# Transformer block: causal ALiBi attention, layer norms, ternary gated feed-forward

A Trainium2 kernel in raw Bass, and a series of changes to it. Each change is traced through the code, then its result is given.

The kernel runs eight batches through attention, a first layer norm, a gated feed-forward with ternary weights and a second layer norm. `order_of_steps` gives one step list that every engine walks: a `FIRST` body, a `Fori` loop from 1 to 7 that overlaps batch `it` with the tail of batch `prev`, and a `LAST` body. PE fills four rotating PSUM banks (`ring`), two banks for row maxima and two accumulators; ACT and DVE drain them, Pool does bf16 and fp16 remainders, masking and `rstd`, and SP issues all DMAs. Queries and keys are split into three bf16 parts and pass through a DRAM scratch into `q_stack` and `k_stack`, beside constant rows for the ALiBi bias and the mask. Counting semaphores order the engines; apart from the fixed setup waits, their thresholds have the form `batch * per_batch + k` and grow from batch to batch.

## The inputs

The reference program's inputs, by name, type and shape:

~~~text
L0_attn_x: float32 [8, 512, 256]
L0_attn_Wqkv: float32 [256, 768]
L0_attn_bqkv: float32 [768]
L0_attn_Wo: float32 [256, 256]
L0_attn_bo: float32 [256]
L0_ffn_W_up: float32 [1024, 256]
L0_ffn_W_gate: float32 [1024, 256]
L0_ffn_W_down: float32 [256, 1024]
~~~

## The kernel

This version passes the check below.

~~~python
from contextlib import ExitStack
import numpy as np
import concourse.bass as bass
from concourse import mybir
F32 = mybir.dt.float32
F16 = mybir.dt.float16
BF16 = mybir.dt.bfloat16
U16 = mybir.dt.uint16
ALU = mybir.AluOpType
ACT = mybir.ActivationFunctionType
AX_X = mybir.AxisListType.X
P = 128
BATCH, SEQ, HID = 8, 512, 256
HEADS = 16
DH = HID // HEADS
EXPERT = 1024
TT = SEQ // P
FT = HID // P
ET = EXPERT // P
QUADS = HEADS // 4
QK_TILES = 2 * FT
LN_EPS = 1e-5
QUANT_EPS = 1e-8
MASKED = -1e30
HIDDEN_SCALE = 0.25
PARTS_Q = [0, 0, 0, 1, 1, 2]
PARTS_K = [0, 1, 2, 0, 1, 0]
DATA_ROWS = DH * len(PARTS_Q)
MAX_ROW = 112
CONST_ROWS = P - DATA_ROWS
GROUP = 40
RING = 4
EXP_UNITS = 10
MAX_UNITS = 11
def max_unit(n):
    if n == 0:
        return [0, 1, 2, 3], 0
    if n < 3:
        return [2 * (n - 1), 2 * (n - 1) + 1], 1
    return ([n - 3], 2) if n < 7 else ([n - 7], 3)
def exp_unit(n):
    pair, k = divmod(n, 5)
    if k == 4:
        return [(2 * pair, 2, 0), (2 * pair + 1, 2, 256)]
    head = 2 * pair + k // 2
    return [(head, 0, 0)] if k % 2 == 0 else [(head, 3, 0), (head, 1, 128)]
def piece(head, key_tile):
    for n in range(EXP_UNITS):
        for h, j, col in exp_unit(n):
            if (h, j) == (head, key_tile):
                return n, col
def spread(main, *others):
    keyed = [((i + 0.5) / len(main), 0, i, s) for i, s in enumerate(main)]
    for o, (steps, lo, hi) in enumerate(others):
        keyed += [(lo + (hi - lo) * (i + 0.5) / len(steps), o + 1, i, s) for i, s in enumerate(steps)]
    return [s for *_, s in sorted(keyed, key=lambda x: x[:3])]
def order_of_steps(now, before):
    def if_now(*s):
        return list(s) if now else []
    def if_before(*s):
        return list(s) if before else []
    steps = if_now(("load_x",)) + if_before(("load_res",))
    steps += if_now(("tx", 0), ("tx", 1))
    steps += if_before(*[("pv", 3, j) for j in range(TT)])
    steps += if_now(("qk", 0), ("qk", 1), ("part2", 0), ("stack_write", 0))
    steps += if_before(("nt", 3))
    steps += if_now(("qk", 2), ("part2", 1), ("stack_write", 1), ("stack_read", 0), ("qk", 3))
    steps += if_before(("at", 0), ("at", 1))
    steps += if_now(("part2", 2), ("stack_write", 2), ("v", 0))
    steps += if_before(*[("wo", t) for t in range(TT)])
    steps += if_now(("part2", 3), ("stack_write", 3), ("stack_read", 1))
    steps += if_before(("ln1",))
    steps += if_now(("v", 1))
    steps += if_before(("x1t", 0), ("x1t", 1))
    maxima = [[("max", g, n) for n in range(MAX_UNITS)] + [("mt", g)] for g in range(QUADS)]
    ffn = []
    for m in range(ET + 2):
        if m < ET:
            ffn += [("up", m)]
        if 1 <= m <= ET:
            ffn += [("hidden_hi", m - 1)]
        if m < ET:
            ffn += [("gate", m)]
        if m >= 2:
            ffn += [("down", m - 2)]
    ffn += [("fin", t) for t in range(TT)] + [("ln2",)]
    if before and now:
        steps += spread(ffn, (maxima[0] + maxima[1], 0.35, 1.0))
        steps.append(("store",))
    elif before:
        steps += ffn + [("store",)]
    elif now:
        steps += maxima[0] + [("abs_sums",)] + maxima[1]
    if not now:
        return steps
    for g in range(QUADS):
        exps = [("exp", g, n) for n in range(EXP_UNITS)]
        others = []
        if g:
            others += [([("pv", g - 1, j) for j in range(TT)], 0.25, 0.75), ([("nt", g - 1)], 0.9, 1.0)]
        if g + 2 < QUADS:
            others.append((maxima[g + 2], 0.0, 1.0))
        if g == 2 and not before:
            others.append(([("wsum",), ("ternary", 0), ("ternary", 1), ("ternary", 2)], 0.3, 1.0))
        steps += spread(exps, *others)
    return steps
RING_STEPS = ("tx", "qk", "v", "at", "wo", "x1t", "up", "gate", "mt", "nt", "exp", "wsum")
FIRST, LOOP, LAST = (order_of_steps(True, False), order_of_steps(True, True), order_of_steps(False, True))
RING_FIRST, RING_LOOP = (sum(s[0] in RING_STEPS for s in steps) for steps in (FIRST, LOOP))
assert RING_LOOP % RING == 0
def block_kernel(nc, x, w_qkv, b_qkv, b_qkv_cols, w_o, b_o, w_up_t, w_gate_t, w_down_t, k_const, q_const, out, scratch):
    ctx = ExitStack()
    with ctx:
        def sb(name, shape, dt):
            return ctx.enter_context(nc.sbuf_tensor(name, shape, dt))
        def sem(name):
            return ctx.enter_context(nc.semaphore(name))
        wqkv = sb("wqkv", [P, FT, 3 * HID], F32)
        wo = sb("wo_w", [P, FT, HID], F32)
        tern_up = sb("tern_up", [P, FT, EXPERT], F16)
        tern_gate = sb("tern_gate", [P, FT, EXPERT], F16)
        tern_down = sb("tern_down", [P, ET, HID], F16)
        bias_cols = sb("bias_cols", [P, 3 * FT], F32)
        bias_v = sb("bias_v", [P, 2, HID], F32)
        bias_o = sb("bias_o", [P, HID], F32)
        ident = sb("ident", [P, P], F32)
        ident_bf = sb("ident_bf", [P, P], BF16)
        causal = sb("causal", [P, P], BF16)
        ones = sb("ones", [P, P], F32)
        half_neg = sb("half_neg", [P, TT], F32)
        abs_sums = sb("abs_sums", [P, 3], F32)
        scales = sb("scales", [P, 3], F32)
        thresholds = sb("thresholds", [P, 3], F32)
        neg_thresholds = sb("neg_thresholds", [P, 3], F32)
        tanh_scale = sb("tanh_scale", [P, 1], F32)
        ffn_scale = sb("ffn_scale", [P, 1], F32)
        xin = sb("xin", [P, TT, HID], F32)
        x_t = sb("x_t", [P, FT, SEQ], F32)
        qk_rest = sb("qk_rest", [P, QK_TILES, SEQ], F32)
        qk_parts = sb("qk_parts", [P, QK_TILES, 3, SEQ], BF16)
        q_stack = sb("q_stack", [P, HEADS, SEQ], BF16)
        k_stack = sb("k_stack", [P, HEADS, SEQ], BF16)
        neg_max = sb("neg_max", [P, QUADS, P], F32)
        max_parts = sb("max_parts", [P, QUADS, 2, P], BF16)
        probs = sb("probs", [P, 2, EXP_UNITS, SEQ], F32)
        v_ones = sb("v_ones", [P, TT, HEADS, 32], F32)
        pv_t = sb("pv_t", [P, 2, SEQ], F32)
        inv_sum = sb("inv_sum", [P, 2, TT * 4, 1], F32)
        attn = sb("attn", [P, TT, HID], F32)
        attn_t = sb("attn_t", [P, FT, SEQ], F32)
        res = sb("res", [P, TT, HID], F32)
        z = sb("z", [P, TT, HID], F32)
        stats = sb("stats", [P, TT, 6], F32)
        mean_var = sb("mean_var", [P, TT, 2], F32)
        var_eps = sb("var_eps", [P, TT], F32)
        rstd = sb("rstd", [P, TT], F32)
        x1 = sb("x1", [P, TT, HID], F32)
        x1_hi = sb("x1_hi", [P, FT, SEQ], F16)
        x1_lo = sb("x1_lo", [P, FT, SEQ], F16)
        gating = sb("gating", [P, 4, SEQ], F32)
        hidden = sb("hidden", [P, 2, SEQ], F32)
        hidden_hi = sb("hidden_hi", [P, ET, SEQ], F16)
        hidden_lo = sb("hidden_lo", [P, ET, SEQ], F16)
        y = sb("y", [P, TT, HID], F32)
        stage_up = gating[:, :, :].rearrange("p a b -> p (a b)")
        stage_gate = hidden_hi[:, :, :].rearrange("p a b -> p (a b)").bitcast(F32)
        stage_down = hidden_lo[:, :, :].rearrange("p a b -> p (a b)").bitcast(F32)
        ring = [ctx.enter_context(nc.psum_tensor(f"ring{i}", [P, 512], F32)) for i in range(RING)]
        max_bank = [ctx.enter_context(nc.psum_tensor(f"max_bank{i}", [P, 512], F32)) for i in range(2)]
        acc = [ctx.enter_context(nc.psum_tensor(f"acc{i}", [P, 512], F32)) for i in range(2)]
        ring_filled = [sem(f"ring_filled{i}") for i in range(RING)]
        ring_drained = [sem(f"ring_drained{i}") for i in range(RING)]
        max_filled = [sem(f"max_filled{i}") for i in range(2)]
        max_drained = [sem(f"max_drained{i}") for i in range(2)]
        acc_filled = [sem(f"acc_filled{i}") for i in range(2)]
        acc_drained = [sem(f"acc_drained{i}") for i in range(2)]
        weights_in = [sem(f"weights_in{i}") for i in range(4)]
        dve_passed, pool_passed, sp_passed = sem("dve_passed"), sem("pool_passed"), sem("sp_passed")
        consts_set = sem("consts_set")
        dve_consts = sem("dve_consts")
        pool_step = sem("pool_step")
        q_bias_scaled = sem("q_bias_scaled")
        abs_summed = sem("abs_summed")
        quant_step = sem("quant_step")
        ternary_done = sem("ternary_done")
        x_in = sem("x_in")
        res_in = sem("res_in")
        res_biased = sem("res_biased")
        qk_rest_done = sem("qk_rest_done")
        qk_mid_done = sem("qk_mid_done")
        qk_split = sem("qk_split")
        parts_written = [sem(f"parts_written{t}") for t in range(QK_TILES)]
        stack_in = [sem(f"stack_in{i}") for i in range(FT)]
        max_hi_done = sem("max_hi_done")
        max_in = [sem(f"max_in{g}") for g in range(QUADS)]
        masked = sem("masked")
        inverted = sem("inverted")
        z_done = sem("z_done")
        stats_done = sem("stats_done")
        moments_done = sem("moments_done")
        var_done = sem("var_done")
        rstd_done = sem("rstd_done")
        x1_done = sem("x1_done")
        x1_hi_done = sem("x1_hi_done")
        tanh_done = sem("tanh_done")
        hidden_hi_done = sem("hidden_hi_done")
        hidden_split = sem("hidden_split")
        y_done = sem("y_done")
        y_stored = sem("y_stored")
        STACK_DMAS = 16 * (len(PARTS_Q) + len(PARTS_K))
        MAX_DMAS = 16 * 2
        def at_least(eng, semaphore, per_batch, batch, k):
            if isinstance(batch, int) and per_batch * batch + k == 0:
                return
            eng.wait_ge(semaphore, batch * per_batch + k)
        class Ring:
            def __init__(self, steps, it):
                self.it = it
                self.at = {s: n for n, s in enumerate(s for s in steps if s[0] in RING_STEPS)}
            def slot(self, step):
                if isinstance(self.it, int) and self.it == 0:
                    return self.at[step] % RING
                return (RING_FIRST + self.at[step]) % RING
            def bank(self, step):
                return ring[self.slot(step)]
            def fills(self, step):
                if isinstance(self.it, int) and self.it == 0:
                    return self.at[step] // RING
                return self.it * (RING_LOOP // RING) + (
                    (RING_FIRST + self.at[step]) // RING - RING_LOOP // RING)
            def wait_free(self, eng, step):
                n = self.fills(step)
                if not (isinstance(n, int) and n == 0):
                    eng.wait_ge(ring_drained[self.slot(step)], n)
            def wait_filled(self, eng, step):
                eng.wait_ge(ring_filled[self.slot(step)], self.fills(step) + 1)
            def wait_drained(self, eng, step):
                eng.wait_ge(ring_drained[self.slot(step)], self.fills(step) + 1)
            def filled(self, instruction, step):
                instruction.then_inc(ring_filled[self.slot(step)], 1)
            def drained(self, instruction, step):
                instruction.then_inc(ring_drained[self.slot(step)], 1)
        def max_at(g, n):
            u = g * MAX_UNITS + n
            return u % 2, u // 2
        MAX_PER_BANK = QUADS * MAX_UNITS // 2
        def iterations(eng, body):
            body(FIRST, 0)
            with eng.Fori(1, BATCH) as it:
                body(LOOP, it)
            body(LAST, BATCH)
        block = ctx.enter_context(nc.Block())
        @block.sync
        def _(sp):
            sp.dma_start(wqkv[:, :, :], w_qkv.rearrange("(t p) n -> p t n", p=P)).then_inc(weights_in[0], 16)
            sp.dma_start(bias_cols[:, :], b_qkv_cols).then_inc(weights_in[0], 16)
            for i in range(2):
                sp.dma_start(bias_v[:, i, :], b_qkv[2 * HID:3 * HID].unsqueeze(0).broadcast_to([P, HID])).then_inc(weights_in[0], 16)
            sp.dma_start(bias_o[:, :], b_o.unsqueeze(0).broadcast_to([P, HID])).then_inc(weights_in[1], 16)
            sp.dma_start(wo[:, :, :], w_o.rearrange("(t p) n -> p t n", p=P)).then_inc(weights_in[1], 16)
            sp.dma_start(k_stack[DATA_ROWS:P, :, :].bitcast(U16), k_const).then_inc(weights_in[2], 16)
            sp.dma_start(q_stack[DATA_ROWS:P, :, :].bitcast(U16),
                         q_const.unsqueeze(1).broadcast_to([CONST_ROWS, HEADS, SEQ])).then_inc(weights_in[2], 16)
            def sp_at_least(semaphore, per_batch, batch, k):
                at_least(sp, semaphore, per_batch, batch, k)
                sp.sem_inc(sp_passed, 1)
            def body(steps, it):
                rg = Ring(steps, it)
                prev = it - 1
                for step in steps:
                    kind = step[0]
                    if kind == "load_x":
                        sp_at_least(qk_split, QK_TILES, it, 0)
                        sp.dma_start(xin[:, :, :], x[it].rearrange("(t p) d -> p t d", p=P)).then_inc(x_in, 16)
                        if isinstance(it, int) and it == 0:
                            sp.dma_start(stage_up, w_up_t.rearrange("(t p) n -> p t n", p=P)).then_inc(weights_in[3], 16)
                            sp.dma_start(stage_gate, w_gate_t.rearrange("(t p) n -> p t n", p=P)).then_inc(weights_in[3], 16)
                            sp.dma_start(stage_down, w_down_t.rearrange("(t p) n -> p t n", p=P)).then_inc(weights_in[3], 16)
                    elif kind == "load_res":
                        sp_at_least(var_done, 2, prev, 0)
                        sp.dma_start(res[:, :, :], x[prev].rearrange("(t p) d -> p t d", p=P)).then_inc(res_in, 16)
                    elif kind == "stack_write":
                        t = step[1]
                        sp_at_least(qk_split, QK_TILES, it, t + 1)
                        sp_at_least(stack_in[t // 2], STACK_DMAS, it, 0)
                        sp.dma_start(scratch[t].rearrange("s p n -> p s n"), qk_parts[:, t, :, :]).then_inc(parts_written[t], 16)
                    elif kind == "stack_read":
                        half = step[1]
                        for t, stack, parts in ((2 * half, q_stack, PARTS_Q), (2 * half + 1, k_stack, PARTS_K)):
                            sp_at_least(parts_written[t], 16, it, 16)
                            sp_at_least(masked, 2 * QUADS, it, 0)
                            for r, part in enumerate(parts):
                                sp.dma_start(
                                    stack[DH * r:DH * (r + 1), HEADS // 2 * half:HEADS // 2 * (half + 1), :],
                                    scratch[t, part].rearrange("(h d) n -> d h n", d=DH),
                                ).then_inc(stack_in[half], 16)
                    elif kind == "mt":
                        g = step[1]
                        rg.wait_drained(sp, step)
                        sp.sem_inc(sp_passed, 1)
                        for part in range(2):
                            sp.dma_start(
                                q_stack[MAX_ROW + part:MAX_ROW + part + 1, 4 * g:4 * g + 4, :],
                                max_parts[0:4 * TT, g, part, :],
                            ).then_inc(max_in[g], 16)
                    elif kind == "store":
                        sp_at_least(y_done, TT, prev, TT)
                        sp.dma_start(out[prev].rearrange("(t p) d -> p t d", p=P), y[:, :, :]).then_inc(y_stored, 16)
            iterations(sp, body)
            sp.wait_ge(y_stored, 16 * BATCH)
            for t in range(QK_TILES):
                sp.wait_ge(parts_written[t], 16 * BATCH)
        @block.tensor
        def _(pe):
            def body(steps, it):
                rg = Ring(steps, it)
                prev = it - 1
                first = isinstance(it, int) and it == 0
                for step in steps:
                    kind = step[0]
                    if kind in RING_STEPS:
                        rg.wait_free(pe, step)
                        bank = rg.bank(step)
                    if kind == "tx":
                        f = step[1]
                        if f == 0:
                            at_least(pe, x_in, 16, it, 16)
                            if first:
                                pe.wait_ge(consts_set, 1)
                        for t in range(TT):
                            mm = pe.transpose(bank[:, P * t:P * (t + 1)], xin[:, t, P * f:P * (f + 1)], ident[:, :])
                        rg.filled(mm, step)
                    elif kind == "qk":
                        t = step[1]
                        if t == 0:
                            rg.wait_drained(pe, ("tx", 0))
                            rg.wait_drained(pe, ("tx", 1))
                            if first:
                                pe.wait_ge(weights_in[0], 64)
                        col = HID * (t % 2) + P * (t // 2)
                        for f in range(FT):
                            mm = pe.matmul(bank[:, :], wqkv[:, f, col:col + P], x_t[:, f, :], start=(f == 0), stop=(f == FT - 1))
                        rg.filled(mm, step)
                    elif kind == "v":
                        for i in range(2):
                            t = 2 * step[1] + i
                            for f in range(FT):
                                mm = pe.matmul(bank[:, HID * i:HID * (i + 1)], x_t[:, f, P * t:P * (t + 1)],
                                               wqkv[:, f, 2 * HID:3 * HID], start=(f == 0), stop=(f == FT - 1))
                        rg.filled(mm, step)
                    elif kind == "max":
                        _, g, n = step
                        k, use = max_at(g, n)
                        if n == 0 and g % 2 == 0:
                            at_least(pe, stack_in[g // 2], STACK_DMAS, it, STACK_DMAS)
                            if first:
                                pe.wait_ge(weights_in[2], 32)
                        at_least(pe, max_drained[k], MAX_PER_BANK, it, use)
                        heads, tile = max_unit(n)
                        width = P * (tile + 1)
                        for i, h in enumerate(heads):
                            o = max_bank[k][:, width * i:width * (i + 1)]
                            pe.matmul(o, q_stack[0:MAX_ROW, 4 * g + h, P * tile:P * (tile + 1)],
                                      k_stack[0:MAX_ROW, 4 * g + h, 0:width], start=True, stop=False)
                            mm = pe.matmul(o[:, width - P:width], ident_bf[:, :], causal[:, :], start=False, stop=True)
                        mm.then_inc(max_filled[k], 1)
                    elif kind == "mt":
                        g = step[1]
                        if first and g == 0:
                            pe.wait_ge(dve_consts, 1)
                        for n in (MAX_UNITS - 2, MAX_UNITS - 1):
                            k, use = max_at(g, n)
                            at_least(pe, max_drained[k], MAX_PER_BANK, it, use + 1)
                        rg.filled(pe.transpose(bank[:, 0:P], neg_max[:, g, :], ident[:, :]), step)
                    elif kind == "exp":
                        _, g, n = step
                        if n == 0:
                            at_least(pe, max_in[g], MAX_DMAS, it, MAX_DMAS)
                        for h, j, col in exp_unit(n):
                            mm = pe.matmul(bank[:, col:col + SEQ - P * j], k_stack[:, 4 * g + h, P * j:P * (j + 1)],
                                           q_stack[:, 4 * g + h, P * j:SEQ], start=True, stop=True)
                        rg.filled(mm, step)
                    elif kind == "pv":
                        _, g, j = step
                        batch = prev if g == 3 else it
                        if j == 0:
                            at_least(pe, masked, 2 * QUADS, batch, 2 * (g + 1))
                            at_least(pe, acc_drained[g % 2], 3, batch, g // 2)
                            if g == 0:
                                rg.wait_drained(pe, ("v", 0))
                                rg.wait_drained(pe, ("v", 1))
                        for h in range(4):
                            n, col = piece(h, j)
                            mm = pe.matmul(acc[g % 2][32 * h:32 * (h + 1), P * j:SEQ], v_ones[:, j, 4 * g + h, :],
                                           probs[:, g % 2, n, col:col + SEQ - P * j], start=(j == 0), stop=(j == TT - 1))
                        if j == TT - 1:
                            mm.then_inc(acc_filled[g % 2], 1)
                    elif kind == "nt":
                        g = step[1]
                        batch = prev if g == 3 else it
                        at_least(pe, acc_drained[g % 2], 3, batch, g // 2 + 1)
                        for t in range(TT):
                            mm = pe.transpose(bank[:, P * t:P * (t + 1)], pv_t[:, g % 2, P * t:P * (t + 1)], ident[:, :])
                        rg.filled(mm, step)
                    elif kind == "at":
                        f = step[1]
                        if f == 0:
                            rg.wait_drained(pe, ("nt", 3))
                        for t in range(TT):
                            mm = pe.transpose(bank[:, P * t:P * (t + 1)], attn[:, t, P * f:P * (f + 1)], ident[:, :])
                        rg.filled(mm, step)
                    elif kind == "wo":
                        t = step[1]
                        if t == 0:
                            rg.wait_drained(pe, ("at", 0))
                            rg.wait_drained(pe, ("at", 1))
                            pe.wait_ge(weights_in[1], 32)
                        for f in range(FT):
                            mm = pe.matmul(bank[:, 0:HID], attn_t[:, f, P * t:P * (t + 1)], wo[:, f, :],
                                           start=(f == 0), stop=(f == FT - 1))
                        rg.filled(mm, step)
                    elif kind == "x1t":
                        f = step[1]
                        if f == 0:
                            at_least(pe, x1_done, TT, prev, TT)
                        for t in range(TT):
                            mm = pe.transpose(bank[:, P * t:P * (t + 1)], x1[:, t, P * f:P * (f + 1)], ident[:, :])
                        rg.filled(mm, step)
                    elif kind in ("up", "gate"):
                        m = step[1]
                        if step == ("up", 0):
                            rg.wait_drained(pe, ("x1t", 0))
                            rg.wait_drained(pe, ("x1t", 1))
                            pe.wait_ge(ternary_done, 3)
                        w = tern_up if kind == "up" else tern_gate
                        for f in range(FT):
                            for part in (x1_hi, x1_lo):
                                mm = pe.matmul(bank[:, :], w[:, f, P * m:P * (m + 1)], part[:, f, :],
                                               start=(f == 0 and part is x1_hi), stop=(f == FT - 1 and part is x1_lo))
                        rg.filled(mm, step)
                    elif kind == "down":
                        m = step[1]
                        if m == 0:
                            for k in range(2):
                                at_least(pe, acc_drained[k], 3, prev, 2)
                        at_least(pe, hidden_split, ET, prev, m + 1)
                        for t in range(TT):
                            for part in (hidden_hi, hidden_lo):
                                mm = pe.matmul(acc[t // 2][:, HID * (t % 2):HID * (t % 2 + 1)], part[:, m, P * t:P * (t + 1)],
                                               tern_down[:, m, :], start=(m == 0 and part is hidden_hi and t % 2 == 0),
                                               stop=(m == ET - 1 and part is hidden_lo), skip_group_check=True)
                            if m == ET - 1 and t % 2 == 1:
                                mm.then_inc(acc_filled[t // 2], 1)
                    elif kind == "wsum":
                        pe.wait_ge(abs_summed, 3)
                        pe.wait_ge(dve_consts, 1)
                        rg.filled(pe.matmul(bank[:, 0:3], ones[:, :], abs_sums[:, :], start=True, stop=True), step)
            iterations(pe, body)
        @block.scalar
        def _(act):
            def body(steps, it):
                rg = Ring(steps, it)
                prev = it - 1
                first = isinstance(it, int) and it == 0
                for step in steps:
                    kind = step[0]
                    if kind == "tx":
                        rg.wait_filled(act, step)
                        rg.drained(act.activation(x_t[:, step[1], :], rg.bank(step)[:, :], ACT.Copy), step)
                    elif kind == "qk":
                        t = step[1]
                        if first and t == 0:
                            act.wait_ge(q_bias_scaled, 1)
                        scale = DH ** -0.5 if t % 2 == 0 else 1.0
                        bias = bias_cols[:, FT * (t % 2) + t // 2:FT * (t % 2) + t // 2 + 1]
                        at_least(act, qk_split, QK_TILES, it, 0)
                        at_least(act, parts_written[t], 16, it, 0)
                        rg.wait_filled(act, step)
                        act.activation(qk_rest[:, t, :], rg.bank(step)[:, :], ACT.Identity, bias=bias, scale=scale)
                        rg.drained(act.activation(qk_parts[:, t, 0, :], rg.bank(step)[:, :], ACT.Identity, bias=bias,
                                                  scale=scale), step)
                    elif kind == "exp":
                        _, g, n = step
                        if n == 0:
                            at_least(act, acc_filled[g % 2], 3, it, g // 2)
                        rg.wait_filled(act, step)
                        rg.drained(act.activation(probs[:, g % 2, n, :], rg.bank(step)[:, :], ACT.Exp), step)
                    elif kind == "pv" and step[2] == TT - 1:
                        g = step[1]
                        batch = prev if g == 3 else it
                        at_least(act, acc_filled[g % 2], 3, batch, g // 2 + 1)
                        act.activation(pv_t[:, g % 2, :], acc[g % 2][:, :], ACT.Copy).then_inc(acc_drained[g % 2], 1)
                    elif kind == "at":
                        rg.wait_filled(act, step)
                        rg.drained(act.activation(attn_t[:, step[1], :], rg.bank(step)[:, :], ACT.Copy), step)
                    elif kind == "x1t":
                        rg.wait_filled(act, step)
                        act.activation(x1_hi[:, step[1], :], rg.bank(step)[:, :], ACT.Copy).then_inc(x1_hi_done, 1)
                    elif kind == "up":
                        m = step[1]
                        if m >= 2:
                            rg.wait_drained(act, ("up", m - 2))
                        rg.wait_filled(act, step)
                        act.activation(gating[:, m % 2, :], rg.bank(step)[:, :], ACT.Tanh,
                                       scale=tanh_scale[:, 0:1]).then_inc(tanh_done, 1)
                    elif kind == "hidden_hi":
                        m = step[1]
                        rg.wait_drained(act, ("gate", m))
                        act.activation(hidden_hi[:, m, :], hidden[:, m % 2, :], ACT.Copy).then_inc(hidden_hi_done, 1)
            iterations(act, body)
        @block.vector
        def _(dve):
            dve.memset(ones[:, :], 1.0)
            dve.memset(half_neg[:, :], -0.5)
            dve.memset(neg_max[:, :, :], 0.0)
            dve.memset(v_ones[:, :, :, :], 1.0).then_inc(dve_consts, 1)
            dve.wait_ge(dve_consts, 1)
            dve.wait_ge(weights_in[0], 64)
            dve.tensor_scalar(bias_cols[:, 0:FT], bias_cols[:, 0:FT], DH ** -0.5, None, ALU.mult).then_inc(q_bias_scaled, 1)
            def normalise(batch, which, target, done):
                at_least(dve, rstd_done, 2, batch, which + 1)
                for t in range(TT):
                    dve.tensor_scalar(target[:, t, :], z[:, t, :], mean_var[:, t, 0:1], rstd[:, t:t + 1],
                                      ALU.subtract, ALU.mult).then_inc(done, 1)
            def variances(batch, which):
                at_least(dve, moments_done, 2 * TT, batch, (which + 1) * TT)
                dve.tensor_scalar(var_eps[:, :], mean_var[:, :, 1], LN_EPS, None, ALU.add).then_inc(var_done, 1)
            def body(steps, it):
                rg = Ring(steps, it)
                prev = it - 1
                first = isinstance(it, int) and it == 0
                for step in steps:
                    kind = step[0]
                    if kind == "part2":
                        t = step[1]
                        at_least(dve, qk_rest_done, QK_TILES, it, t + 1)
                        dve.tensor_copy(qk_parts[:, t, 1, :], qk_rest[:, t, :]).then_inc(qk_mid_done, 1)
                    elif kind == "v":
                        u = step[1]
                        if first and u == 0:
                            dve.wait_ge(dve_consts, 1)
                        rg.wait_filled(dve, step)
                        rg.drained(dve.tensor_tensor(
                            v_ones[:, 2 * u:2 * u + 2, :, 0:DH].rearrange("p t h d -> p (t h) d"),
                            rg.bank(step)[:, :].rearrange("p (s d) -> p s d", d=DH),
                            bias_v[:, :, :].rearrange("p t (h d) -> p (t h) d", d=DH), ALU.add), step)
                    elif kind == "max":
                        _, g, n = step
                        k, use = max_at(g, n)
                        heads, tile = max_unit(n)
                        width = P * (tile + 1)
                        at_least(dve, max_filled[k], MAX_PER_BANK, it, use + 1)
                        first_col = 4 * heads[0] + tile
                        dve.tensor_reduce(
                            neg_max[:, g, first_col:first_col + 4 * (len(heads) - 1) + 1:4],
                            max_bank[k][:, 0:width * len(heads)].rearrange("p (h j) -> p h j", j=width),
                            AX_X, ALU.max, negate=True).then_inc(max_drained[k], 1)
                    elif kind == "mt":
                        g = step[1]
                        at_least(dve, max_in[g], MAX_DMAS, it, 0)
                        rg.wait_filled(dve, step)
                        m_t = rg.bank(step)[0:4 * TT, 0:P]
                        dve.tensor_copy(max_parts[0:4 * TT, g, 0, :], m_t).then_inc(max_hi_done, 1)
                        at_least(dve, max_hi_done, QUADS, it, g + 1)
                        rg.drained(dve.tensor_tensor(max_parts[0:4 * TT, g, 1, :], m_t, max_parts[0:4 * TT, g, 0, :],
                                                     ALU.subtract), step)
                    elif kind == "nt":
                        g = step[1]
                        batch = prev if g == 3 else it
                        rg.wait_filled(dve, step)
                        heads = rg.bank(step)[:, :].rearrange("p (s c) -> p s c", c=32)
                        dve.reciprocal(inv_sum[:, g % 2, :, :], heads[:, :, DH:DH + 1]).then_inc(inverted, 1)
                        at_least(dve, inverted, QUADS, batch, g + 1)
                        rg.drained(dve.tensor_tensor(
                            attn[:, :, 4 * DH * g:4 * DH * (g + 1)].rearrange("p t (h d) -> p t h d", d=DH),
                            heads[:, :, 0:DH].rearrange("p (t h) d -> p t h d", t=TT),
                            inv_sum[:, g % 2, :, :].rearrange("p (t h) o -> p t h o", t=TT).broadcast_to([P, TT, 4, DH]),
                            ALU.mult), step)
                    elif kind == "wo":
                        t = step[1]
                        if t == 0:
                            at_least(dve, res_biased, 1, prev, 1)
                        rg.wait_filled(dve, step)
                        rg.drained(dve.tensor_tensor(z[:, t, :], rg.bank(step)[:, 0:HID], res[:, t, :], ALU.add), step)
                        rg.wait_drained(dve, step)
                        dve.bn_stats(stats[:, t, :], z[:, t, :]).then_inc(stats_done, 1)
                        at_least(dve, stats_done, TT + 2, prev, t + 1)
                        dve.sem_inc(dve_passed, 1)
                        dve.bn_aggr(mean_var[:, t, :], stats[:, t, :]).then_inc(moments_done, 1)
                        if t == TT - 1:
                            variances(prev, 0)
                    elif kind == "ln1":
                        normalise(prev, 0, x1, x1_done)
                    elif kind == "x1t":
                        f = step[1]
                        at_least(dve, x1_hi_done, FT, prev, f + 1)
                        rg.drained(dve.tensor_tensor(x1_lo[:, f, :], rg.bank(step)[:, :], x1_hi[:, f, :], ALU.subtract), step)
                    elif kind == "up":
                        m = step[1]
                        at_least(dve, tanh_done, ET, prev, m + 1)
                        rg.drained(dve.scalar_tensor_tensor(
                            out=gating[:, 2 + m % 2, :], in0=gating[:, m % 2, :], scalar=1.0, in1=rg.bank(step)[:, :],
                            op0=ALU.add, op1=ALU.mult), step)
                    elif kind == "gate":
                        m = step[1]
                        if m >= 2:
                            at_least(dve, hidden_split, ET, prev, m - 1)
                        rg.wait_filled(dve, step)
                        rg.wait_drained(dve, ("up", m))
                        rg.drained(dve.scalar_tensor_tensor(
                            out=hidden[:, m % 2, :], in0=gating[:, 2 + m % 2, :], scalar=HIDDEN_SCALE,
                            in1=rg.bank(step)[:, :], op0=ALU.mult, op1=ALU.mult), step)
                    elif kind == "fin":
                        t = step[1]
                        if t % 2 == 0:
                            at_least(dve, acc_filled[t // 2], 3, prev, 3)
                        dve.scalar_tensor_tensor(
                            out=z[:, t, :], in0=acc[t // 2][:, HID * (t % 2):HID * (t % 2 + 1)], scalar=ffn_scale[:, 0:1],
                            in1=x1[:, t, :], op0=ALU.mult, op1=ALU.add).then_inc(z_done, 1)
                        at_least(dve, z_done, TT, prev, t + 1)
                        ins = dve.bn_stats(stats[:, t, :], z[:, t, :])
                        if t % 2 == 0:
                            ins.then_inc(stats_done, 1)
                            at_least(dve, stats_done, TT + 2, prev, TT + t // 2 + 1)
                        else:
                            ins.then_inc(acc_drained[t // 2], 1)
                            at_least(dve, acc_drained[t // 2], 3, prev, 3)
                        dve.sem_inc(dve_passed, 1)
                        dve.bn_aggr(mean_var[:, t, :], stats[:, t, :]).then_inc(moments_done, 1)
                        if t == TT - 1:
                            variances(prev, 1)
                    elif kind == "ln2":
                        at_least(dve, y_stored, 16, prev, 0)
                        normalise(prev, 1, y, y_done)
                    elif kind == "abs_sums":
                        dve.wait_ge(weights_in[3], 48)
                        for i, w in enumerate((stage_up, stage_gate, stage_down)):
                            dve.tensor_reduce(abs_sums[:, i:i + 1], w, AX_X, ALU.add,
                                              apply_absolute_value=True).then_inc(abs_summed, 1)
                    elif kind == "wsum":
                        rg.wait_filled(dve, step)
                        rg.drained(dve.tensor_scalar(scales[:, :], rg.bank(step)[:, 0:3], 1.0 / (EXPERT * HID), QUANT_EPS,
                                                     ALU.mult, ALU.add), step)
                        rg.wait_drained(dve, step)
                        dve.tensor_scalar(thresholds[:, :], scales[:, :], 0.5, None, ALU.mult).then_inc(quant_step, 1)
                        dve.tensor_scalar(neg_thresholds[:, :], scales[:, :], -0.5, None, ALU.mult).then_inc(quant_step, 1)
                        dve.tensor_scalar(tanh_scale[:, :], scales[:, 0:1], 0.5, None, ALU.mult).then_inc(quant_step, 1)
                        dve.tensor_scalar(ffn_scale[:, :], scales[:, 1:2], scales[:, 2:3], 1.0 / HIDDEN_SCALE,
                                          ALU.mult, ALU.mult).then_inc(quant_step, 1)
                        dve.wait_ge(quant_step, 4)
                        dve.tensor_tensor(ffn_scale[:, :], ffn_scale[:, :], tanh_scale[:, :], ALU.mult).then_inc(quant_step, 1)
                    elif kind == "ternary":
                        i = step[1]
                        w = (stage_up, stage_gate, stage_down)[i]
                        t = (tern_up, tern_gate, tern_down)[i][:, :, :].rearrange("p a b -> p (a b)")
                        dve.tensor_scalar(t, w, neg_thresholds[:, i:i + 1], None, ALU.is_lt).then_inc(quant_step, 1)
                        dve.wait_ge(quant_step, 6 + i)
                        dve.scalar_tensor_tensor(out=t, in0=w, scalar=thresholds[:, i:i + 1], in1=t,
                                                 op0=ALU.is_gt, op1=ALU.subtract).then_inc(ternary_done, 1)
            iterations(dve, body)
        @block.gpsimd
        def _(pool):
            pool.memset(ident[:, :], 0.0).then_inc(pool_step, 1)
            pool.memset(causal[:, :], 0.0).then_inc(pool_step, 1)
            pool.wait_ge(pool_step, 2)
            pool.affine_select(out=ident[:, :], in_=ident[:, :], compare_op=ALU.not_equal, fill=1.0, base=0,
                               pattern=[[-1, P]], channel_multiplier=1).then_inc(pool_step, 1)
            pool.affine_select(out=causal[:, :], in_=causal[:, :], compare_op=ALU.is_ge, fill=MASKED, base=0,
                               pattern=[[-1, P]], channel_multiplier=1).then_inc(pool_step, 1)
            pool.wait_ge(pool_step, 4)
            pool.tensor_copy(ident_bf[:, :], ident[:, :]).then_inc(consts_set, 1)
            pool.wait_ge(dve_consts, 1)
            def keep_past(v, blocks):
                return pool.affine_select(out=v, in_=v, compare_op=ALU.is_ge, fill=0.0, base=0,
                                          pattern=([[0, blocks]] if blocks > 1 else []) + [[1, P]], channel_multiplier=-1)
            def body(steps, it):
                rg = Ring(steps, it)
                prev = it - 1
                for step in steps:
                    kind = step[0]
                    if kind == "load_res":
                        at_least(pool, res_in, 16, prev, 16)
                        pool.wait_ge(weights_in[1], 32)
                        for t in range(TT):
                            ins = pool.tensor_tensor(res[:, t, :], res[:, t, :], bias_o[:, :], ALU.add)
                        ins.then_inc(res_biased, 1)
                    elif kind == "qk":
                        t = step[1]
                        rg.wait_drained(pool, step)
                        pool.tensor_tensor(qk_rest[:, t, :], qk_rest[:, t, :], qk_parts[:, t, 0, :],
                                           ALU.subtract).then_inc(qk_rest_done, 1)
                    elif kind == "part2":
                        t = step[1]
                        at_least(pool, qk_mid_done, QK_TILES, it, t + 1)
                        pool.tensor_tensor(qk_parts[:, t, 2, :], qk_rest[:, t, :], qk_parts[:, t, 1, :],
                                           ALU.subtract).then_inc(qk_split, 1)
                    elif kind in ("ln1", "ln2"):
                        at_least(pool, var_done, 2, prev, 1 if kind == "ln1" else 2)
                        pool.tensor_tensor(rstd[:, :], var_eps[:, :], half_neg[:, :], ALU.pow).then_inc(rstd_done, 1)
                    elif kind == "hidden_hi":
                        m = step[1]
                        at_least(pool, hidden_hi_done, ET, prev, m + 1)
                        pool.tensor_tensor(hidden_lo[:, m, :], hidden[:, m % 2, :], hidden_hi[:, m, :],
                                           ALU.subtract).then_inc(hidden_split, 1)
                    elif kind == "exp" and step[2] % 5 == 4:
                        _, g, n = step
                        rg.wait_drained(pool, step)
                        pool.sem_inc(pool_passed, 1)
                        pair = probs[:, g % 2, n - 4:n + 1, :]
                        keep_past(pair[:, :, 0:P], 5)
                        keep_past(pair[:, 1:4:2, P:2 * P], 2)
                        keep_past(pair[:, 4, 2 * P:3 * P], 1).then_inc(masked, 1)
            iterations(pool, body)
def bf16_parts(values):
    parts = []
    for _ in range(3):
        bits = values.view(np.uint32) & np.uint32(0xFFFF0000)
        parts.append((bits >> np.uint32(16)).astype(np.uint16))
        values = values - bits.view(np.float32)
    return parts
def constant_rows():
    one, masked = 0x3F80, bf16_parts(np.asarray([MASKED], np.float32))[0][0]
    slopes = np.asarray([1.0 / 2 ** (k / 2) for k in range(HEADS)], np.float32)
    position = np.arange(SEQ)
    k_rows = np.zeros((CONST_ROWS, HEADS, SEQ), np.uint16)
    q_rows = np.zeros((CONST_ROWS, SEQ), np.uint16)
    k_rows[0:3] = bf16_parts(slopes[:, None] * position.astype(np.float32)[None, :])
    q_rows[0:3] = one
    for group in range(MAX_ROW - DATA_ROWS - 3):
        q_rows[3 + group, position // GROUP == group] = one
        k_rows[3 + group, :, position // GROUP > group] = masked
    k_rows[MAX_ROW - DATA_ROWS:MAX_ROW - DATA_ROWS + 2] = one
    return k_rows, q_rows
def kernel(L0_attn_x, L0_attn_Wqkv, L0_attn_bqkv, L0_attn_Wo, L0_attn_bo, L0_ffn_W_up, L0_ffn_W_gate, L0_ffn_W_down):
    import concourse.bacc as bacc
    from concourse.bass_utils import run_bass_kernel_spmd
    k_rows, q_rows = constant_rows()
    arrays = {
        "x_dram": np.ascontiguousarray(L0_attn_x),
        "w_qkv_dram": np.ascontiguousarray(L0_attn_Wqkv),
        "b_qkv_dram": np.ascontiguousarray(L0_attn_bqkv),
        "b_qkv_cols_dram": np.ascontiguousarray(np.asarray(L0_attn_bqkv).reshape(3 * FT, P).T),
        "w_o_dram": np.ascontiguousarray(L0_attn_Wo),
        "b_o_dram": np.ascontiguousarray(L0_attn_bo),
        "w_up_dram": np.ascontiguousarray(np.asarray(L0_ffn_W_up).T),
        "w_gate_dram": np.ascontiguousarray(np.asarray(L0_ffn_W_gate).T),
        "w_down_dram": np.ascontiguousarray(np.asarray(L0_ffn_W_down).T),
        "k_const_dram": k_rows,
        "q_const_dram": q_rows,
    }
    nc = bacc.Bacc("TRN2", target_bir_lowering=False, num_devices=1)
    args = [nc.dram_tensor(name, a.shape, mybir.dt.from_np(a.dtype), kind="ExternalInput").ap() for name, a in arrays.items()]
    out = nc.dram_tensor("out_dram", (BATCH, SEQ, HID), F32, kind="ExternalOutput").ap()
    scratch = nc.dram_tensor("qk_scratch", (QK_TILES, 3, P, SEQ), BF16, kind="Internal").ap()
    block_kernel(nc, *args, out, scratch)
    r = run_bass_kernel_spmd(nc, [arrays], core_ids=[0])
    return r.results[0]["out_dram"]
~~~

## The check

Each version is built for the chip and then run in the instruction-level simulator with its race detector on. The run must end, and the outputs must be finite and agree with the reference within bounds. A version can fail by a data race (a PSUM bank conflict among them), a semaphore race, a deadlock, NaN or inf, wrong values, a read of memory that it has not written, or a refusal by the build. The simulator fills memory that was never written with NaN and refuses most reads of bytes that still belong to an earlier tile.

## Change 1, to the kernel above

~~~diff
--- before.py
+++ after.py
@@ -252,6 +252,8 @@
         block = ctx.enter_context(nc.Block())
         @block.sync
         def _(sp):
+            sp.sem_inc(var_done, 2)
+            sp.sem_inc(y_stored, 16)
             sp.dma_start(wqkv[:, :, :], w_qkv.rearrange("(t p) n -> p t n", p=P)).then_inc(weights_in[0], 16)
             sp.dma_start(bias_cols[:, :], b_qkv_cols).then_inc(weights_in[0], 16)
             for i in range(2):
@@ -277,7 +279,7 @@
                             sp.dma_start(stage_gate, w_gate_t.rearrange("(t p) n -> p t n", p=P)).then_inc(weights_in[3], 16)
                             sp.dma_start(stage_down, w_down_t.rearrange("(t p) n -> p t n", p=P)).then_inc(weights_in[3], 16)
                     elif kind == "load_res":
-                        sp_at_least(var_done, 2, prev, 0)
+                        sp_at_least(var_done, 2, it, 0)
                         sp.dma_start(res[:, :, :], x[prev].rearrange("(t p) d -> p t d", p=P)).then_inc(res_in, 16)
                     elif kind == "stack_write":
                         t = step[1]
@@ -304,7 +306,8 @@
                                 max_parts[0:4 * TT, g, part, :],
                             ).then_inc(max_in[g], 16)
                     elif kind == "store":
-                        sp_at_least(y_done, TT, prev, TT)
+                        sp.wait_ge(weights_in[0], 64)
+                        at_least(sp, y_done, TT, prev, TT)
                         sp.dma_start(out[prev].rearrange("(t p) d -> p t d", p=P), y[:, :, :]).then_inc(y_stored, 16)
             iterations(sp, body)
             sp.wait_ge(y_stored, 16 * BATCH)
@@ -354,7 +357,8 @@
                         if n == 0 and g % 2 == 0:
                             at_least(pe, stack_in[g // 2], STACK_DMAS, it, STACK_DMAS)
                             if first:
-                                pe.wait_ge(weights_in[2], 32)
+                                pe.wait_ge(weights_in[2], 16)
+                                pe.wait_ge(dve_consts, 1)
                         at_least(pe, max_drained[k], MAX_PER_BANK, it, use)
                         heads, tile = max_unit(n)
                         width = P * (tile + 1)
@@ -366,8 +370,6 @@
                         mm.then_inc(max_filled[k], 1)
                     elif kind == "mt":
                         g = step[1]
-                        if first and g == 0:
-                            pe.wait_ge(dve_consts, 1)
                         for n in (MAX_UNITS - 2, MAX_UNITS - 1):
                             k, use = max_at(g, n)
                             at_least(pe, max_drained[k], MAX_PER_BANK, it, use + 1)
@@ -630,7 +632,7 @@
                         if t == TT - 1:
                             variances(prev, 1)
                     elif kind == "ln2":
-                        at_least(dve, y_stored, 16, prev, 0)
+                        at_least(dve, y_stored, 16, it, 0)
                         normalise(prev, 1, y, y_done)
                     elif kind == "abs_sums":
                         dve.wait_ge(weights_in[3], 48)
@@ -695,7 +697,7 @@
                         pool.tensor_tensor(qk_parts[:, t, 2, :], qk_rest[:, t, :], qk_parts[:, t, 1, :],
                                            ALU.subtract).then_inc(qk_split, 1)
                     elif kind in ("ln1", "ln2"):
-                        at_least(pool, var_done, 2, prev, 1 if kind == "ln1" else 2)
+                        at_least(pool, var_done, 2, it, 1 if kind == "ln1" else 2)
                         pool.tensor_tensor(rstd[:, :], var_eps[:, :], half_neg[:, :], ALU.pow).then_inc(rstd_done, 1)
                     elif kind == "hidden_hi":
                         m = step[1]
~~~

The change seeds `var_done` and `y_stored` from SP, shifts several of their waits by one batch, rewrites the waits before the store, and alters two first-batch PE waits. Two things are to be checked: whether the final `y_stored` wait covers the last store, and whether the `weights_in[2]` wait covers both constant-row DMAs before the `max` matmuls read `q_stack` and `k_stack`.

`sp.sem_inc(y_stored, 16)` runs before SP's first DMA, and eight `store` DMAs add 16 each, so `y_stored` ends at 16 + 128 = 144. SP closes with `sp.wait_ge(y_stored, 16 * BATCH)`, which is 128. DVE's last `ln2`, with `it` = 8, also waits for 128: the seed and seven stores. Only behind that does DVE write `y` and bring `y_done` to 32, which SP awaits before it issues the eighth store. The count is thus already 128 when SP reaches its closing wait, and that wait passes while the eighth store is in flight. The `parts_written` waits behind it concern earlier DMAs.

The two constant-row DMAs bring `weights_in[2]` to 32, and 16 alone can be a mixture. The line above, however, asks `stack_in` for 192, the full counts of twelve later SP reads. Each read spans 16 partitions and so all 16 engines, and each engine's increment lands behind its earlier writes. That place holds.

The largest `y_stored` threshold is 128, so the increments to 144 stay unawaited and the program can end before `out[7]` has landed.

Verdict: it fails with a semaphore race.

Result: the version failed with a semaphore race.

~~~text
SemaphoreRace: The program ends on core 0 but no engine of the core is ordered after these semaphore increments. Wait for each on core 0 before the program ends (a plain Pool drain also waits for Pool's own DMAs):
  semaphore $160 y_stored: SP (I-276) (incremented it to 144)
~~~

## Change 2, to the kernel above

~~~diff
--- before.py
+++ after.py
@@ -252,6 +252,8 @@
         block = ctx.enter_context(nc.Block())
         @block.sync
         def _(sp):
+            sp.sem_inc(var_done, 2)
+            sp.sem_inc(y_stored, 16)
             sp.dma_start(wqkv[:, :, :], w_qkv.rearrange("(t p) n -> p t n", p=P)).then_inc(weights_in[0], 16)
             sp.dma_start(bias_cols[:, :], b_qkv_cols).then_inc(weights_in[0], 16)
             for i in range(2):
@@ -277,7 +279,7 @@
                             sp.dma_start(stage_gate, w_gate_t.rearrange("(t p) n -> p t n", p=P)).then_inc(weights_in[3], 16)
                             sp.dma_start(stage_down, w_down_t.rearrange("(t p) n -> p t n", p=P)).then_inc(weights_in[3], 16)
                     elif kind == "load_res":
-                        sp_at_least(var_done, 2, prev, 0)
+                        sp_at_least(var_done, 2, it, 0)
                         sp.dma_start(res[:, :, :], x[prev].rearrange("(t p) d -> p t d", p=P)).then_inc(res_in, 16)
                     elif kind == "stack_write":
                         t = step[1]
@@ -307,7 +309,7 @@
                         sp_at_least(y_done, TT, prev, TT)
                         sp.dma_start(out[prev].rearrange("(t p) d -> p t d", p=P), y[:, :, :]).then_inc(y_stored, 16)
             iterations(sp, body)
-            sp.wait_ge(y_stored, 16 * BATCH)
+            sp.wait_ge(y_stored, 16 * (BATCH + 1))
             for t in range(QK_TILES):
                 sp.wait_ge(parts_written[t], 16 * BATCH)
         @block.tensor
@@ -630,7 +632,7 @@
                         if t == TT - 1:
                             variances(prev, 1)
                     elif kind == "ln2":
-                        at_least(dve, y_stored, 16, prev, 0)
+                        at_least(dve, y_stored, 16, it, 0)
                         normalise(prev, 1, y, y_done)
                     elif kind == "abs_sums":
                         dve.wait_ge(weights_in[3], 48)
@@ -695,7 +697,7 @@
                         pool.tensor_tensor(qk_parts[:, t, 2, :], qk_rest[:, t, :], qk_parts[:, t, 1, :],
                                            ALU.subtract).then_inc(qk_split, 1)
                     elif kind in ("ln1", "ln2"):
-                        at_least(pool, var_done, 2, prev, 1 if kind == "ln1" else 2)
+                        at_least(pool, var_done, 2, it, 1 if kind == "ln1" else 2)
                         pool.tensor_tensor(rstd[:, :], var_eps[:, :], half_neg[:, :], ALU.pow).then_inc(rstd_done, 1)
                     elif kind == "hidden_hi":
                         m = step[1]
~~~

The change adds 2 to `var_done` and 16 to `y_stored` at the start of SP's program and raises the thresholds of their waits to match. Two things are to be checked: whether every `y_stored` wait, given SP and DMA increments on one semaphore, still implies the stores it stands for, and whether every `var_done` wait still implies the `var_eps` write it stands for.

`y_stored` starts at the seed of 16 and each store DMA adds 16, so n stores make 16 + 16n. DVE's `ln2` for batch `prev` now waits for `16*it` = 16 + `16*prev`, which needs the `prev` earlier stores; in trip 1 the seed alone meets it. SP's closing wait is `16 * (BATCH + 1)` = 144 = 16 + 128, all eight stores. Each `ln2` awaits the previous store before `y_done` releases the next one, so two stores never mix partial counts, and each threshold implies the stores it stands for.

`var_done` starts at 2, and `variances` adds one for each normalisation, two a batch. Pool's `ln1` waits for `2*it + 1` = 2 + `2*prev` + 1, which is batch `prev`'s first `var_eps` write. Its `ln2` waits for `2*it + 2`, the second write. DVE passes `rstd_done` in `normalise` before it writes `var_eps` again, so Pool has read it by then. `load_res` waits for `2*it` = 2 + `2*prev`, both writes of every earlier batch, which stand behind the `wo` additions that read `res`. Each threshold keeps its meaning.

Verdict: it passes the check.

Result: the version passed the check.

## Change 3, on top of change 2

~~~diff
--- before.py
+++ after.py
@@ -356,7 +356,8 @@
                         if n == 0 and g % 2 == 0:
                             at_least(pe, stack_in[g // 2], STACK_DMAS, it, STACK_DMAS)
                             if first:
-                                pe.wait_ge(weights_in[2], 32)
+                                pe.wait_ge(weights_in[2], 16)
+                                pe.wait_ge(dve_consts, 1)
                         at_least(pe, max_drained[k], MAX_PER_BANK, it, use)
                         heads, tile = max_unit(n)
                         width = P * (tile + 1)
@@ -368,8 +369,6 @@
                         mm.then_inc(max_filled[k], 1)
                     elif kind == "mt":
                         g = step[1]
-                        if first and g == 0:
-                            pe.wait_ge(dve_consts, 1)
                         for n in (MAX_UNITS - 2, MAX_UNITS - 1):
                             k, use = max_at(g, n)
                             at_least(pe, max_drained[k], MAX_PER_BANK, it, use + 1)
~~~

The change lowers PE's first-batch wait on `weights_in[2]` from 32 to 16 and moves its `dve_consts` wait from `mt` to the first `max` unit. Two things are to be checked: whether the constant rows of both `k_stack` and `q_stack` have landed before the `max` matmuls read them, and whether the `neg_max` memset is ordered before the first `mt` transpose.

SP issues the `k_const` and `q_const` DMAs before `iterations(sp, body)`, hence before every `stack_read`. They bring `weights_in[2]` to 32, so 16 alone does not name both. The line above, `at_least(pe, stack_in[g // 2], STACK_DMAS, it, STACK_DMAS)`, asks in batch 0 for 16 × 12 = 192, the full counts of twelve reads. Each read has 16 as its outermost size on both sides, `stack[DH * r:DH * (r + 1), ...]` and `d h n`, so it runs on all 16 engines. The Trainium skill's page "DMA: Bandwidth & Descriptors" states that an engine's semaphore increment lands only after every earlier write from that engine. At 192 both sets of constant rows are in place, whichever engines carried them, and so are their own increments up to 32, which no wait names any more.

On DVE's strict FIFO queue the `neg_max` memset stands before the `v_ones` memset that raises `dve_consts`. PE now waits for it at `("max", 0, 0)`, and `maxima[0]` ends with `("mt", 0)`, so the transpose comes later in PE's program. `mt` also waits for `max_drained` of the last two units, raised by reductions queued on DVE behind the memset.

Verdict: it passes the check.

Result: the version passed the check.

## Change 4, to the kernel above

~~~diff
--- before.py
+++ after.py
@@ -252,6 +252,8 @@
         block = ctx.enter_context(nc.Block())
         @block.sync
         def _(sp):
+            sp.sem_inc(var_done, 2)
+            sp.sem_inc(y_stored, 16)
             sp.dma_start(wqkv[:, :, :], w_qkv.rearrange("(t p) n -> p t n", p=P)).then_inc(weights_in[0], 16)
             sp.dma_start(bias_cols[:, :], b_qkv_cols).then_inc(weights_in[0], 16)
             for i in range(2):
~~~

The change has SP add 2 to `var_done` and 16 to `y_stored` before its first DMA, with every wait on them left as printed. Two things are to be checked: whether Pool's `var_done` waits still hold `rstd` back until `var_eps` is written for that normalisation, and whether the `y_stored` waits still cover the stores that read `y`.

DVE's `variances` raises `var_done` once per normalisation, and SP's seed puts 2 beneath that count. In trip 1, `prev` = 0, Pool's `part2` 3 waits on a DVE copy queued behind `variances(prev, 0)`, so `ln1` still reads a written `var_eps`, and `var_done` is then 3. Pool next does `hidden_hi` 0 to 7 and comes to `ln2`, whose wait is `2*0 + 2` = 2. It passes at once, and the `pow` reads `var_eps` with `ln1`'s values. DVE's second write still lies ahead: it follows PE's `down` 7 and the four `fin` steps, and `variances(prev, 1)` waits only on `moments_done`. That write is ordered behind Pool's `hidden_hi` 7, through `hidden_split`, but not behind the `pow` after it.

`y_stored` holds a second fault. `ln2` waits for `16*prev`, which the seed and `prev - 1` stores satisfy, and the closing 128 covers seven stores. These thresholds first matter in trip 2 and at the end, so the unordered read and write of `var_eps` in trip 1 is met first; it also gives `ln2` the wrong variance.

Verdict: it fails with a data race.

Result: the version failed with a data race.

~~~text
RaceCondition: Single-core race (core 0)
WRITE(var_eps) without proper synchronization with prior op READ(var_eps) which is Pool instruction #64, but this WRITE is only synchronized with Pool instructions through #63.
Prior Instruction I-2911 :  PL TensorTensor wait:S[var_done]>=R[Pool_tmp_2908] out=[dt.float32@rstd_set:[[4, 128], [1, 4]]] in=[dt.float32@var_eps_set:[[4, 128], [1, 4]], dt.float32@half_neg_set:[[4, 128], [1, 4]]] op=AluOpType.pow  update:S[rstd_done]++1
[cut]
~~~

## Change 5, to the kernel above

~~~diff
--- before.py
+++ after.py
@@ -145,7 +145,7 @@
         probs = sb("probs", [P, 2, EXP_UNITS, SEQ], F32)
         v_ones = sb("v_ones", [P, TT, HEADS, 32], F32)
         pv_t = sb("pv_t", [P, 2, SEQ], F32)
-        inv_sum = sb("inv_sum", [P, 2, TT * 4, 1], F32)
+        inv_sum = sb("inv_sum", [P, TT * 4, 1], F32)
         attn = sb("attn", [P, TT, HID], F32)
         attn_t = sb("attn_t", [P, FT, SEQ], F32)
         res = sb("res", [P, TT, HID], F32)
@@ -569,12 +569,12 @@
                         batch = prev if g == 3 else it
                         rg.wait_filled(dve, step)
                         heads = rg.bank(step)[:, :].rearrange("p (s c) -> p s c", c=32)
-                        dve.reciprocal(inv_sum[:, g % 2, :, :], heads[:, :, DH:DH + 1]).then_inc(inverted, 1)
+                        dve.reciprocal(inv_sum[:, :, :], heads[:, :, DH:DH + 1]).then_inc(inverted, 1)
                         at_least(dve, inverted, QUADS, batch, g + 1)
                         rg.drained(dve.tensor_tensor(
                             attn[:, :, 4 * DH * g:4 * DH * (g + 1)].rearrange("p t (h d) -> p t h d", d=DH),
                             heads[:, :, 0:DH].rearrange("p (t h) d -> p t h d", t=TT),
-                            inv_sum[:, g % 2, :, :].rearrange("p (t h) o -> p t h o", t=TT).broadcast_to([P, TT, 4, DH]),
+                            inv_sum[:, :, :].rearrange("p (t h) o -> p t h o", t=TT).broadcast_to([P, TT, 4, DH]),
                             ALU.mult), step)
                     elif kind == "wo":
                         t = step[1]
~~~

The change reduces `inv_sum` from two buffers, selected by `g % 2`, to one buffer that every `nt` step uses. Two things are to be checked: whether the multiply of one `nt` step has finished reading `inv_sum` before the next step's `reciprocal` writes it, and whether the `inverted` wait ensures each multiply reads its own group's reciprocals.

In the `LOOP` body `("nt", 2)` sorts behind `("exp", 3, 9)` and is the last step. It is ring step 79, and (56 + 79) % 4 is slot 3. In a following loop trip `tx` 0, `tx` 1, `qk` 0 and `qk` 1 come before `("nt", 3)`; `qk` 1 takes slot 3 again, so PE awaits the multiply's `ring_drained` before it can fill `nt` 3. `LAST` begins with `load_res`, the `pv` steps and `("nt", 3)`, its first ring step, in slot 0. There PE awaits slot 0's earlier drain, made by ACT for `("exp", 3, 7)`, and `acc_drained[1]`, also from ACT. DVE's `reciprocal` waits only for that fill. The `nt` 2 multiply, whose completion raises slot 3's `ring_drained`, is not behind it, yet both use the single `inv_sum`.

The `inverted` wait holds: it asks for `4*batch + g + 1`, the count that the step's own `reciprocal` produces.

The write of `inv_sum` is thus unordered with the read before it. Both stand in DVE's in-order queue, but by the Trainium skill's page "VectorE: DVE Perf Modes" a next op that is not held starts before the pipe has emptied, and no wait on the multiply stands between them.

Verdict: it fails with a data race.

Result: the version failed with a data race.

~~~text
RaceCondition: Single-core race (core 0)
WRITE(inv_sum) without proper synchronization with prior op READ(inv_sum) which is DVE instruction #910, but this WRITE is only synchronized with DVE instructions through #909.
Prior Instruction I-2620 : DVE TensorTensor wait:S[inverted]>=R[DVE_tmp_2251] out=[dt.float32@attn_set+128:[[1024, 128], [256, 4], [1, 64]]] in=[dt.float32@ring3_set:[[512, 128], [32, 16], [1, 16]], dt.float32@inv_sum_set:[[16, 128], [1, 16], [0, 16]]] op=AluOpType.mult  update:S[ring_drained3]++1
Current Instruction I-2624 : DVE Reciprocal wait:S[ring_filled0]>=155 out=[dt.float32@inv_sum_set:[[16, 128], [1, 16]]] in=[dt.float32@ring0_set+16:[[512, 128], [32, 16]]]  update:S[inverted]++1
~~~
